# A change to a kernel

A Trainium2 kernel in raw Bass. Each change is traced through the code before it is run; then its result is given, and at the end why.

## The inputs

From the reference program:

~~~python
kernel_name = 'mk_prb_d2_jaxref_r8_1ea637'
~~~

The reference program's inputs, by name, type and shape:

~~~text
L0_attn_input_tensor: float32 [8, 512, 128]
L0_attn_in_proj_w: float32 [512, 128]
L0_attn_conv_w: float32 [256, 4]
L0_attn_conv_b: float32 [256]
L0_attn_x_proj_w: float32 [40, 256]
L0_attn_dt_proj_w: float32 [256, 8]
L0_attn_dt_proj_b: float32 [256]
L0_attn_A_log: float32 [256, 16]
L0_attn_D_skip: float32 [256]
L0_attn_out_proj_w: float32 [128, 256]
L0_attn_ln0_g: float32 [128]
L0_attn_ln0_b: float32 [128]
L0_attn_q_w: float32 [128, 128]
L0_attn_q_b: float32 [128]
L0_attn_k_w: float32 [128, 128]
L0_attn_k_b: float32 [128]
L0_attn_w_g: float32 [128, 1]
L0_attn_proj_w: float32 [128, 128]
L0_attn_proj_b: float32 [128]
L0_attn_fl_w: float32 [128, 128]
L0_attn_fl_b: float32 [128]
L0_attn_lni_g: float32 [128]
L0_attn_lni_b: float32 [128]
L0_attn_ln1_g: float32 [128]
L0_attn_ln1_b: float32 [128]
L0_attn_d1_w: float32 [512, 128]
L0_attn_d1_b: float32 [512]
L0_attn_d2_w: float32 [128, 512]
L0_attn_d2_b: float32 [128]
L0_attn_ln2_g: float32 [128]
L0_attn_ln2_b: float32 [128]
L0_ffn_W1: float32 [8, 128, 512]
L0_ffn_b1: float32 [8, 512]
L0_ffn_W2: float32 [8, 512, 128]
L0_ffn_b2: float32 [8, 128]
L0_ffn_Wr: float32 [128, 8]
L0_ffn_br: float32 [8]
L0_ffn_gamma: float32 [128]
L0_ffn_beta: float32 [128]
L1_attn_wq: float32 [1024, 128]
L1_attn_bq: float32 [1024]
L1_attn_wk: float32 [1024, 128]
L1_attn_bk: float32 [1024]
L1_attn_wv: float32 [1024, 128]
L1_attn_bv: float32 [1024]
L1_attn_wo: float32 [128, 1024]
L1_attn_bo: float32 [128]
L1_ffn_Wg: float32 [128, 8]
L1_ffn_bg: float32 [8]
L1_ffn_W1: float32 [8, 128, 512]
L1_ffn_W2: float32 [8, 512, 128]
L1_ffn_W3: float32 [8, 128, 512]
~~~

## The kernel

This version passes the check below. Parts that the changes do not touch are left out, as marked.

~~~python
from contextlib import ExitStack
import numpy as np
import concourse.bass as bass
from concourse import mybir
ALU = mybir.AluOpType
ACT = mybir.ActivationFunctionType
AX = mybir.AxisListType
F32 = mybir.dt.float32
BF16 = mybir.dt.bfloat16
U32 = mybir.dt.uint32
I32 = mybir.dt.int32
B, S, D = 8, 512, 128
P = 128
TILES = S // P
INNER = 2 * D
HALVES = INNER // P
STATES = 16
RANK = D // 16
TAPS = 4
PAD = TAPS - 1
HEADS, DK = 16, 64
PAIRS = HEADS // 2
EXPERTS = 8
HID = 4 * D
CHUNKS = HID // P
# ... lines 26 to 47 left out
        self.sem, self.per, self.unit = ctx.enter_context(nc.semaphore(name)), per, unit
    def at(self, b, k=None):
        k = self.per if k is None else k
        return b * (self.per * self.unit) + (2 * self.per + k) * self.unit
# ... lines 52 to 61 left out
        self.s_centred = Signal(ctx, nc, f"{name}_centred", 1)
# ... lines 63 to 66 left out
def build(nc, xT, weights, vecs, conv_rows, dt_w, a_log, moe_up, moe_gate, moe_down, experts,
          row_biases, cos, sin, identity, causal, row_of, in_u_w, outT):
    ctx = ExitStack()
    with ctx:
        def sb(name, shape, dt=F32):
            return ctx.enter_context(nc.sbuf_tensor(name, shape, dt))
# ... lines 73 to 76 left out
        def w(name, lo=0, n=P):
            at = WEIGHTS[name][0] + lo
            return W[:, at:at + n]
        def vec(name, k=0):
            at = VECS[name][0] + k
            return V_[:, at:at + 1]
# ... lines 83 to 89 left out
        ident = sb("ident", [P, P])
# ... lines 91 to 98 left out
        X = sb("X", [P, S])
        XN = sb("XN", [P, PAD + S])
        xn = XN[:, PAD:PAD + S]
        US = sb("US", [P, HALVES, S])
# ... lines 103 to 108 left out
        HC = sb("HC", [P, 2, HALVES, S])
        Y = sb("Y", [P, HALVES, S])
        S3 = sb("S3", [96, S], BF16)
        S3B = sb("S3B", [96, S], BF16)
        FT = sb("FT", [P, S])
# ... lines 114 to 116 left out
        M0 = sb("M0", [P, S])
        XNB = sb("XNB", [P, S])
        X2 = sb("X2", [P, S])
        XN2 = sb("XN2", [P, S])
        EW = sb("EW", [P, PICKS, EXPERT_COLS])
        REG = sb("REG", [P, 20, S])
        def reg(k):
            return REG[:, k, :]
        CX, CSQ, CR, H, QP, KP, Q, KN, LNI = (reg(k) for k in range(9))
# ... lines 126 to 129 left out
        V = REG[:, 0:8, :].rearrange("p (t h) s -> p t (h s)", t=TILES)
# ... lines 131 to 133 left out
        PT = REG[:, 16:18, :]
        O, OT = reg(18), reg(19)
# ... lines 136 to 147 left out
        FB, FC, FM = (ctx.enter_context(nc.psum_tensor(n, [P, S], F32)) for n in ("FB", "FC", "FM"))
        G = [ctx.enter_context(nc.psum_tensor(f"G{k}", [P, S], F32)) for k in range(5)]
        N_CONST = 15
        n_loads = 16 * N_CONST
        dve_passed, pool_passed, sp_passed = (ctx.enter_context(nc.semaphore(f"{e}_passed")) for e in ("dve", "pool", "sp"))
# ... lines 153 to 160 left out
        xn_done = signal("xn_done")
# ... lines 162 to 179 left out
        hc_mul = signal("hc_mul", STATES)
        y_add = signal("y_add", STATES)
        y_gate = signal("y_gate")
        m_mm = signal("m_mm")
        m0_d = signal("m0_d")
        xnb_d = signal("xnb_d")
# ... lines 186 to 216 left out
        yf_d = signal("yf_d", 5)
        l0f_d = signal("l0f_d", 2)
        x2_d = signal("x2_d")
        xn2_d = signal("xn2_d")
        v_mm, v_copy = signal("v_mm", 2 * TILES), signal("v_copy", 2 * TILES)
        pj_mm = signal("pj_mm", 2 * PAIRS)
        rot_d = signal("rot_d", 3 * 2 * PAIRS)
# ... lines 224 to 227 left out
        p_exp = signal("p_exp", HEADS * TILES)
        pt_mm = signal("pt_mm", HEADS * TILES)
        pt_copy = signal("pt_copy", HEADS * TILES)
# ... lines 231 to 234 left out
        ot_copy = signal("ot_copy", PAIRS)
# ... lines 236 to 245 left out
        sx_d = signal("sx_d", EXPERTS * CHUNKS)
        hh_d = signal("hh_d", EXPERTS * CHUNKS)
        dn_mm = signal("dn_mm", EXPERTS * CHUNKS)
        out_d = signal("out_d")
        n1 = Norm(ctx, nc, "norm_x", X[:, :], x_in, 1e-5, xn, FT[:, :], stats[:, 0, :, 0:TILES])
        n0 = Norm(ctx, nc, "norm_0", M0[:, :], m0_d, 1e-12, CX, CSQ, stats[:, 1, :, 0:TILES])
# ... lines 252 to 267 left out
        by_pool = [du_d, skip_y, y_add, y_gate, xnb_d, rope_d]
        by_sp = [x_in, xb_in, *ew_in, out_st, idx_rd]
        F_STEPS, T_STEPS = 29, EXPERTS * CHUNKS
        X_AFTER = {0: 1, 1: 2, 2: 3, 6: 4, 7: 5, 8: 6, 10: 7, 11: 8}
        T_USES = [("w", 0)]
        for e in range(EXPERTS):
            T_USES += [("c", CHUNKS * e + c) for c in range(CHUNKS)]
# ... lines 275 to 289 stand in the diff
                ("mean_i", "b", FM, (ni.s_centred, 1)), ("ss", "b", FM, (qk_root, 2)),
                ("spread_q", "b", FC, (qn_d, 1)), ("spread_k", "b", FB, (kn_d, 1)), ("spread_i", "b", FM, (lni_d, 1)),
                ("qw", "b", FC, (g_act, 1)), ("wb", "b", FB, (wb_d, 1)), ("u1", "f", FM, (u_silu, 2)),
                ("proj", "b", FB, (hsm_d, 1)), ("r0", "f", FM, (r_silu, 1)), ("fl", "b", FC, (m1_d, 1)),
                ("r1", "f", FM, (r_silu, 2)), ("mean_1", "b", FB, (n_1.s_centred, 1)),
                ("var_1", "b", FC, (n_1.s_root, 1)), ("bc", "f", FM, (bc_split, 2)), ("spread_1", "b", FB, (h2_d, 1)),
                ("dt", "f", FM, (dt_copy, 1)), ("d1_0", "b", FB, (d1_gelu, 1)), ("d1_1", "b", FC, (d1_gelu, 2)),
# ... lines 297 to 306 left out
        F_BANK = {key: bank for key, (of, bank, read) in F_USES.items()}
        n1.key, n0.key, ni.key, n_1.key, n_2.key, nf.key, nx.key = "x0i12fn"
        def read_before(key, of):
            keys = list(F_USES)
            for k in reversed(keys[:keys.index(key)]):
                if F_USES[k][0] in of and F_USES[k][1] is F_USES[key][1]:
                    return F_USES[k][0], F_USES[k][2]
            return None
        N_TILES = HEADS * TILES
# ... lines 316 to 321 stand in the diff
        uses = []
        def note_use(key, freed_by):
            ring_bank[key] = RING[len(uses) % len(RING)]
            ring_free[key] = uses[-len(RING)] if len(uses) >= len(RING) else None
            uses.append(freed_by)
        for m in range(2):
            note_use(("proj", m), (rot_d, 3 * m + 2))
        for n in range(AHEAD):
            note_use(("score", n), (p_exp, n + 1))
        for n in range(N_TILES):
            if n % PER_PAIR in PROJECT_AT and n // PER_PAIR + 1 < PAIRS:
                m = 2 * (n // PER_PAIR + 1) + PROJECT_AT.index(n % PER_PAIR)
# ... lines 334 to 339 stand in the diff
            phase_1(0, None, 1)
            phase_2(0, 1)
# ... lines 342 to 347 left out
        def each_step(b, t, f, filter_step, token_use, front_start):
            for kind, k in PHASE_1:
                if kind == "f" and b is not None:
                    filter_step(b, k, f)
                if kind == "t" and t is not None:
                    token_use(t, *T_USES[k])
                if kind == "x" and f is not None:
                    front_start(f, k, b)
        @block.sync
        def _(sp):
            for s in by_sp:
                s.head_start(sp)
            for dst, src in ((W[:, :], weights), (V_[:, :], vecs), (dt_lhs[:, :], dt_w), (a_neg[:, :, :], a_log),
                             (ident[:, :], identity), (causal_f, causal), (row_of_sb[:, :], row_of),
# ... lines 362 to 366 left out
            def load_x(b):
                sp.wait_ge(n1.s_centred.sem, n1.s_centred.at(b - 1))
                sp.dma_start(X[:, :], xT[b]).then_inc(x_in.sem, 16)
            def phase_1(b, t, f):
                if f is not None:
                    load_x(f)
                if b is not None:
                    sp.wait_ge(wo_mm.sem, wo_mm.at(b - 1))
                    sp.dma_start(XB, xT[b]).then_inc(xb_in.sem, 16)
                    for k in range(PICKS):
                        sp.wait_ge(e2_mm.sem, e2_mm.at(b - 1))
                        sp.sem_inc(sp_passed, 1)
                        sp.wait_ge(x2_d.sem, x2_d.at(b - 1))
                        sp.sem_inc(sp_passed, 1)
                        sp.wait_ge(rt_d.sem, rt_d.at(b, 7))
                        sp.sem_inc(sp_passed, 1)
                        e = sp.value_load(pick_i[0:1, k:k + 1], min_val=0, max_val=EXPERTS - 1)
                        sp.dma_start(EW[:, k, :], experts[bass.ds(e, 1), :, :].rearrange("a p c -> (a p) c")).then_inc(ew_in[k].sem, 16)
                    sp.sem_inc(idx_rd.sem, 1)
# ... lines 386 to 393 left out
        def _(pe):
# ... lines 395 to 397 left out
            pe.wait_ge(s_made, 12)
            pe.wait_ge(s_made_pool, 1)
# ... lines 400 to 407 stand in the diff
                return F_BANK[key]
            def mean(n, of, b, f):
                out = bank("mean_" + n.key, b, f)
                pe.wait_ge(n.ready.sem, n.ready.at(of))
                pe.matmul(out[:, :], avg[:, :], n.x, start=True, stop=True).then_inc(n.s_mean.sem, 1)
            def token_sums(out, col, x, weights):
                for t in range(TILES):
                    mm = pe.matmul(out[:, col + t:col + t + 1], x[:, t * P:(t + 1) * P], weights[:, 0:1], start=True, stop=True)
                return mm
            def spread(out, columns, t0=0):
                for t in range(TILES):
                    mm = pe.matmul(out[:, t * P:(t + 1) * P], columns[:, t0 + t:t0 + t + 1].to_broadcast([P, P]), ident[:, :],
# ... lines 420 to 429 left out
            def front_start(f, p, b):
# ... lines 431 to 436 left out
                elif p in (3, 4):
# ... lines 438 to 440 left out
                    for tap in range(TAPS):
                        mm = pe.matmul(out[:, :], conv_w[:, tap, h * P:(h + 1) * P], XN[:, tap:tap + S],
                                       start=tap == 0, stop=tap == TAPS - 1)
                    mm.then_inc(u_mm.sem, 1)
                elif p in (5, 6):
                    h = p - 5
                    out = bank(f"r{h}", b, f)
                    pe.matmul(out[:, :], w("in_res", h * P), xn, start=True, stop=True).then_inc(r_mm.sem, 1)
                elif p == 7:
                    out = bank("bc", b, f)
                    pe.wait_ge(u_silu.sem, u_silu.at(f))
                    for h in range(HALVES):
                        mm = pe.matmul(out[0:96, :], w("x_bc", h * 96, 96), US[:, h, :], start=h == 0, stop=h == 1)
                    mm.then_inc(bc_mm.sem, 1)
                elif p == 8:
                    out = bank("dt", b, f)
                    for h in range(HALVES):
                        mm = pe.matmul(out[0:RANK, :], w("x_dt", h * RANK, RANK), US[:, h, :], start=h == 0, stop=h == 1)
                    mm.then_inc(dt_mm.sem, 1)
            def front_delta(f, b):
                pe.wait_ge(dt_copy.sem, dt_copy.at(f))
                if b is not None:
                    pe.wait_ge(nx.s_root.sem, nx.s_root.at(b, 1))
                pe.matmul(FB[:, :], dt_lhs[:, 0:P], DT, start=True, stop=True).then_inc(dp_mm.sem, 1)
# ... lines 465 to 490 stand in the diff
                    pe.wait_ge(xm_d.sem, xm_d.at(b))
                    pe.matmul(out[0:1, 16:16 + EXPERTS], small[:, 0:1], w("router", 0, EXPERTS), start=True, stop=True).then_inc(lg_mm.sem, 1)
                    var(n0, b, b, f)
                elif p == 2:
                    spread_root(n0, b, b, f)
                elif p == 3:
                    q_bank, k_bank = bank("q", b, f), bank("k", b, f)
# ... lines 498 to 545 left out
                elif p == 14:
                    for c in range(2, CHUNKS):
                        pe.wait_ge(d1_gelu.sem, d1_gelu.at(b, c + 1))
                        mm = pe.matmul(F_BANK["d2"][:, :], w("d2", c * D), F1[:, c, :], start=False, stop=c == CHUNKS - 1)
                    mm.then_inc(d2_mm.sem, 1)
# ... lines 551 to 563 left out
            def expert_up(b, k, c0, f):
                pe.wait_ge(ew_in[k].sem, ew_in[k].at(b))
                for c in (c0, c0 + 1):
                    out = bank(f"up{k * CHUNKS + c}", b, f)
                    pe.matmul(out[:, :], EW[:, k, c * P:(c + 1) * P], XNB[:, :], start=True, stop=True).then_inc(e1_mm.sem, 1)
            def expert_down(b, k, c0, f):
                out = bank(f"down{k}", b, f) if c0 == 0 else F_BANK[f"down{k}"]
                for c in (c0, c0 + 1):
                    pe.wait_ge(e1_gelu.sem, e1_gelu.at(b, k * CHUNKS + c + 1))
                    mm = pe.matmul(out[:, :], EW[:, k, HID + c * D:HID + (c + 1) * D], F1[:, c, :],
                                   start=c == 0, stop=c == CHUNKS - 1)
                mm.then_inc(e2_mm.sem, 1)
            def token_use(b, kind, k):
                use = T_USES.index((kind, k))
                if use >= 2:
                    before, m = T_USES[use - 2]
                    read = xs_d if before == "w" else hh_d
                    pe.wait_ge(read.sem, read.at(b, m + 1))
                g = T_PAIR[(kind, k)]
                if kind == "w":
                    spread(G[g], gate_s[:, :, 48 + k]).then_inc(wt_mm.sem, 1)
                    return
                e, c = k // CHUNKS, k % CHUNKS
                if c == 0:
                    pe.wait_ge(xs_d.sem, xs_d.at(b, e + 1))
                pe.matmul(G[g][:, :], up_w[:, e, c * P:(c + 1) * P], XS[:, e % 2, :], start=True, stop=True)
                pe.matmul(G[g + 1][:, :], gate_w[:, e, c * P:(c + 1) * P], XS[:, e % 2, :], start=True, stop=True).then_inc(ug_mm.sem, 1)
                if k >= 2:
                    down(b, k - 2)
# ... lines 593 to 596 left out
            def gate(b):
                pe.wait_ge(out_d.sem, out_d.at(b - 1))
                pe.wait_ge(xn2_d.sem, xn2_d.at(b))
                for t in range(TILES):
                    mm = pe.matmul(G[4][:, t * 8:(t + 1) * 8], XN2[:, t * P:(t + 1) * P], w("gate", 0, EXPERTS), start=True, stop=True)
                mm.then_inc(gl_mm.sem, 1)
            def values_in(b):
# ... lines 604 to 611 stand in the diff
                    pe.wait_ge(freed[0].sem, freed[0].at(b, freed[1]))
                return ring_bank[key]
            def project(b, m):
                j, name = m // 2, ("wq", "wk")[m % 2]
                bank = take(b, ("proj", m))
                pe.matmul(bank[:, :], w(name, j * P), XN2[:, :], start=True, stop=True).then_inc(pj_mm.sem, 1)
            def score(b, n):
# ... lines 619 to 621 left out
                bank = take(b, ("score", n))
                if i == 0:
                    pe.wait_ge(rope_d.sem, rope_d.at(b, 2 * j + 2))
                pe.matmul(bank[:, 0:width], QK[lo:lo + DK, j % 2, 0, t * P:(t + 1) * P],
                          QK[lo:lo + DK, j % 2, 1, 0:width], start=True, stop=False)
                pe.matmul(bank[:, t * P:width], ident_bf[:, :], causal_bf[:, :], start=False, stop=True).then_inc(sc_mm.sem, 1)
            def turn(b, n):
                t = n % TILES
# ... lines 630 to 637 stand in the diff
            def weigh_values(b, n):
                j, i = n // PER_PAIR, n % PER_PAIR
                t, h = i % TILES, i // TILES
                pe.wait_ge(pt_copy.sem, pt_copy.at(b, n + 1))
# ... lines 642 to 644 left out
                for c in range(t + 1):
                    mm = pe.matmul(G[3][:, col:col + DK], PT[:, n % 2, c * P:(c + 1) * P],
                                   V[:, c, j * P + h * DK:j * P + (h + 1) * DK], start=c == 0, stop=c == t)
# ... lines 648 to 656 stand in the diff
                pe.matmul(G[4][:, :], w("wo", j * D), OT, start=j == 0, stop=j == PAIRS - 1,
                          skip_group_check=True).then_inc(wo_mm.sem, 1)
            def phase_1(b, t, f):
                if t is not None:
                    pe.wait_ge(p_exp.sem, p_exp.at(t))
                    pe.wait_ge(x3_d.sem, x3_d.at(t))
                    pe.wait_ge(gt_d.sem, gt_d.at(t))
                each_step(b, t, f, filter_step, token_use, front_start)
                if t is not None:
                    down(t, T_STEPS - 2)
                    down(t, T_STEPS - 1)
# ... lines 668 to 700 stand in the diff
                for p in range(9):
# ... lines 702 to 709 stand in the diff
            for s in by_act:
                s.head_start(act)
# ... lines 712 to 714 left out
            def square(n, b):
                act.wait_ge(n.s_centred.sem, n.s_centred.at(b))
                act.activation(n.square, n.centred, ACT.Square).then_inc(n.s_square.sem, 1)
            def front_start(f, p, b):
# ... lines 719 to 721 left out
                elif p in (3, 4):
                    h = p - 3
                    if h == 0:
                        act.wait_ge(y_gate.sem, y_gate.at(f - 1))
                    act.wait_ge(u_mm.sem, u_mm.at(f, h + 1))
                    act.activation(US[:, h, :], F_BANK[f"u{h}"][:, :], ACT.Silu, bias=vec("conv_b", h)).then_inc(u_silu.sem, 1)
                elif p in (5, 6):
                    h = p - 5
                    act.wait_ge(r_mm.sem, r_mm.at(f, h + 1))
                    act.activation(SR[:, h, :], F_BANK[f"r{h}"][:, :], ACT.Silu).then_inc(r_silu.sem, 1)
            def softplus(b, part):
                if part == 0:
                    act.wait_ge(scan_d.sem, scan_d.at(b - 1))
                    act.wait_ge(ug_mm.sem, ug_mm.at(b - 2))
                    for h, bank in ((0, FB), (1, FC)):
                        act.wait_ge(dp_mm.sem, dp_mm.at(b, h + 1))
                        act.activation(D1[:, h, :], bank[:, :], ACT.Abs, bias=vec("dt_b", h)).then_inc(soft.sem, 1)
                    act.wait_ge(soft.sem, soft.at(b, 2))
                    act.activation(D1[:, :, :], D1[:, :, :], ACT.Exp, scale=-1.0).then_inc(soft.sem, 1)
                else:
                    act.wait_ge(wide_d.sem, wide_d.at(b, 2))
                    act.activation(DELTA[:, :, :], DELTA[:, :, :], ACT.Ln).then_inc(soft.sem, 1)
            def front_step(b, n):
                if n == 0:
                    act.wait_ge(delta_d.sem, delta_d.at(b))
                if n >= 2:
                    act.wait_ge(scan_d.sem, scan_d.at(b, n - 1))
                for h in range(HALVES):
                    act.activation(DA[:, n % 2, h, 1:S], DELTA[:, h, 1:S], ACT.Exp,
                                   scale=a_neg[:, h, n:n + 1]).then_inc(da_exp.sem, 1)
            def filter_step(b, p, f):
# ... lines 753 to 761 left out
                elif p == 2:
                    act.wait_ge(rt_d.sem, rt_d.at(b, 3))
                    act.activation(small[0:1, 16:24], small[0:1, 8:16], ACT.Exp, bias=small[0:1, 5:6], accum_out=small[0:1, 6:7]).then_inc(rt_act.sem, 1)
                elif p == 4:
                    act.wait_ge(rt_d.sem, rt_d.at(b, 8))
                    act.activation(small[0:1, 38:40], small[0:1, 24:26], ACT.Exp, bias=small[0:1, 7:8], accum_out=small[0:1, 36:37]).then_inc(rt_act.sem, 1)
# ... lines 768 to 770 left out
                elif p == 6:
                    act.wait_ge(gu_d.sem, gu_d.at(b, 1))
                    act.activation(YF, F_BANK["qw"][:, :], ACT.Square, accum_out=small[:, 43:44]).then_inc(g_act.sem, 1)
                elif p in (9, 15, 23, 26):
                    square({9: n_1, 15: n_2, 23: nf, 26: nx}[p], b)
                elif p in (12, 13):
                    for c in (2 * (p - 12), 2 * (p - 12) + 1):
                        act.wait_ge(d1_mm.sem, d1_mm.at(b, c + 1))
                        act.activation(F1[:, c, :], F_BANK[f"d1_{c}"][:, :], ACT.Gelu, bias=vec("d1_b", c)).then_inc(d1_gelu.sem, 1)
                elif p in (18, 19, 20, 21):
                    k, c0 = (p - 18) // 2, 2 * ((p - 18) % 2)
                    for c in (c0, c0 + 1):
                        n = k * CHUNKS + c
                        act.wait_ge(e1_mm.sem, e1_mm.at(b, n + 1))
                        if k:
                            act.wait_ge(e2_mm.sem, e2_mm.at(b, c // 2 + 1))
                        at = HID + CHUNKS * D + c
                        act.activation(F1[:, c, :], F_BANK[f"up{n}"][:, :], ACT.Gelu, bias=EW[:, k, at:at + 1]).then_inc(e1_gelu.sem, 1)
            def token_use(b, kind, n):
                if kind == "c":
                    act.wait_ge(ug_mm.sem, ug_mm.at(b, n + 1))
                    if n >= 2:
                        act.wait_ge(hh_d.sem, hh_d.at(b, n - 1))
                    act.activation(SL[:, n % 2, :], G[T_PAIR[(kind, n)]][:, :], ACT.Tanh, scale=0.5).then_inc(sl_act.sem, 1)
            def gate(b):
                act.wait_ge(gt_d.sem, gt_d.at(b, 7))
                act.activation(gate_s[:, :, 26:27], gate_s[:, :, 25:26], ACT.Exp).then_inc(gt_act.sem, 1)
# ... lines 798 to 804 stand in the diff
                act.wait_ge(nm_d.sem, nm_d.at(b, n + 1))
                if n >= 2:
# ... lines 807 to 809 left out
                act.activation(PR[:, n % 2, 0:width], ring_bank[("score", n)][:, 0:width], ACT.Exp, scale=DK ** -0.5,
                               bias=maxes[:, j % 2, 1, i:i + 1], accum_out=rows[:, j % 2, 0, i:i + 1]).then_inc(p_exp.sem, 1)
            def copy_turned(b, n):
# ... lines 813 to 816 left out
                act.activation(PT[:, n % 2, 0:width], G[2][:, 0:width], ACT.Copy).then_inc(pt_copy.sem, 1)
            def copy_out(b, j):
# ... lines 819 to 825 stand in the diff
                if f is not None:
                    softplus(f, 0)
                values_in(b, 0, 4)
                gate(b)
                if f is not None:
                    softplus(f, 1)
                values_in(b, 4, 2 * TILES)
                exponentials(b, 0)
# ... lines 834 to 844 stand in the diff
                if f is not None:
                    act.wait_ge(da_exp.sem, da_exp.at(f))
                    act.wait_ge(du_d.sem, du_d.at(f))
                act.activation(XNF, XN2[:, :], ACT.Copy).then_inc(xnf_d.sem, 1)
# ... lines 849 to 857 left out
        def _(dve):
# ... lines 859 to 865 left out
            dve.tensor_copy(ident_bf[:, :], ident[:, :]).then_inc(s_made, 1)
            dve.tensor_copy(causal_bf[:, :], causal_f).then_inc(s_made, 1)
            dve.tensor_copy(pick[:, :, :], row_of_sb[:, :].unsqueeze(2).to_broadcast([96, 2 * STATES, P])).then_inc(s_made, 1)
# ... lines 869 to 897 left out
            def front_start(f, p, b):
                if p == 0:
                    dve.wait_ge(xnb_d.sem, xnb_d.at(f - 1))
# ... lines 901 to 904 left out
                elif p == 2:
                    dve.wait_ge(n1.s_spread.sem, n1.s_spread.at(f))
                    dve.tensor_tensor(xn, xn, F_BANK["spread_x"][:, :], ALU.mult).then_inc(xn_done.sem, 1)
# ... lines 908 to 920 left out
                    dve.tensor_copy(S3[64:96, :], R1[64:96, :]).then_inc(bc_split.sem, 1)
                elif p == 8:
# ... lines 923 to 932 stand in the diff
                dve.wait_ge(wide_d.sem, wide_d.at(b, 1))
                dve.scalar_tensor_tensor(D1[:, :, :], DELTA[:, :, :], -1.0, D1[:, :, :], ALU.add, ALU.subtract).then_inc(wide_d.sem, 1)
                dve.wait_ge(wide_d.sem, wide_d.at(b, 2))
                dve.wait_ge(relu_d.sem, relu_d.at(b))
                dve.tensor_tensor(HS[:, :, :], HS[:, :, :], D1[:, :, :], ALU.subtract).then_inc(wide_d.sem, 1)
            def softplus_end(b):
                dve.wait_ge(soft.sem, soft.at(b, 4))
                dve.wait_ge(wide_d.sem, wide_d.at(b, 3))
                dve.tensor_tensor(DELTA[:, :, :], HS[:, :, :], DELTA[:, :, :], ALU.add).then_inc(delta_d.sem, 1)
            def front_step(b, n, part):
                if part == 0:
                    dve.wait_ge(b_mm.sem, b_mm.at(b, n + 1))
                    if n == 0:
                        dve.wait_ge(du_d.sem, du_d.at(b))
                    dve.tensor_tensor(D1[:, :, :], DU[:, :, :], FB[:, :].unsqueeze(1).to_broadcast([P, HALVES, S]), ALU.mult).then_inc(db_mul.sem, 1)
                elif part == 1:
                    dve.wait_ge(db_mul.sem, db_mul.at(b, n + 1))
                    dve.wait_ge(da_exp.sem, da_exp.at(b, 2 * n + 2))
                    dve.tensor_tensor_scan(HS[:, :, :].rearrange("p h s -> p (h s)"), DA[:, n % 2, :, :].rearrange("p h s -> p (h s)"),
                                           D1[:, :, :].rearrange("p h s -> p (h s)"), 0.0, ALU.mult, ALU.add).then_inc(scan_d.sem, 1)
                else:
                    dve.wait_ge(scan_d.sem, scan_d.at(b, n + 1))
                    dve.wait_ge(c_mm.sem, c_mm.at(b, n + 1))
                    if n >= 2:
                        dve.wait_ge(y_add.sem, y_add.at(b, n - 1))
                    elif n == 0:
# ... lines 959 to 970 stand in the diff
                    dve.wait_ge(xm_d.sem, xm_d.at(b, 1))
                    dve.tensor_scalar(small[:, 0:1], small[:, 1:2], 1.0 / S, None, ALU.mult).then_inc(xm_d.sem, 1)
                elif p == 1:
                    root(n0, b)
                    dve.wait_ge(lg_mm.sem, lg_mm.at(b))
                    dve.tensor_tensor(small[0:1, 8:16], F_BANK["var_0"][0:1, 16:24], row_bias[0:1, 0:8], ALU.add).then_inc(rt_d.sem, 1)
# ... lines 977 to 982 left out
                elif p == 3:
                    dve.wait_ge(qsq_d.sem, qsq_d.at(b))
                    dve.tensor_scalar(QP, F_BANK["q"][:, :], vec("q_b"), None, ALU.add).then_inc(qp_d.sem, 1)
                    dve.wait_ge(ksq_d.sem, ksq_d.at(b))
                    dve.tensor_scalar(KP, F_BANK["k"][:, :], vec("k_b"), None, ALU.add).then_inc(kp_d.sem, 1)
# ... lines 988 to 1053 left out
                elif p == 18:
                    dve.wait_ge(xb_in.sem, xb_in.at(b))
                    dve.wait_ge(l0a_d.sem, l0a_d.at(b, 2))
                    dve.tensor_tensor(L0A, L0A, XB, ALU.add).then_inc(l0a_d.sem, 1)
# ... lines 1058 to 1062 left out
                    dve.tensor_scalar(small[:, 34:35], EW[:, 0, at:at + 1], w0, None, ALU.mult).then_inc(yf_d.sem, 1)
                    dve.wait_ge(yf_d.sem, yf_d.at(b, 1))
                    dve.scalar_tensor_tensor(small[:, 35:36], EW[:, 1, at:at + 1], w1, small[:, 34:35], ALU.mult, ALU.add).then_inc(yf_d.sem, 1)
                    dve.wait_ge(yf_d.sem, yf_d.at(b, 2))
                    dve.tensor_scalar(YF, XNB[:, :], small[:, 35:36], None, ALU.add).then_inc(yf_d.sem, 1)
                elif p in (20, 22):
                    k = (p - 20) // 2
                    dve.wait_ge(yf_d.sem, yf_d.at(b, 3 + k))
                    dve.wait_ge(e2_mm.sem, e2_mm.at(b, 2 * k + 2))
                    dve.scalar_tensor_tensor(YF, F_BANK["down0"][:, :], small[:, 32 + k:33 + k], YF, ALU.mult, ALU.add).then_inc(yf_d.sem, 1)
                elif p == 25:
                    affine(nf, b, YF, vec("gamma"), vec("beta"), l0f_d)
                    dve.wait_ge(l0f_d.sem, l0f_d.at(b))
                    dve.wait_ge(l0a_d.sem, l0a_d.at(b))
                    dve.tensor_tensor(X2[:, :], YF, L0A, ALU.add).then_inc(x2_d.sem, 1)
                elif p == 28:
                    dve.wait_ge(nx.s_spread.sem, nx.s_spread.at(b))
                    dve.tensor_tensor(XN2[:, :], nx.centred, F_BANK["spread_n"][:, :], ALU.mult).then_inc(xn2_d.sem, 1)
            def token_use(b, kind, n):
                g = T_PAIR[(kind, n)]
                if kind == "w":
                    dve.wait_ge(wt_mm.sem, wt_mm.at(b, n + 1))
                    if n >= 2:
                        dve.wait_ge(ug_mm.sem, ug_mm.at(b, CHUNKS * (n - 1)))
                    if n == 0:
                        dve.wait_ge(xnf_d.sem, xnf_d.at(b))
                    dve.tensor_tensor(XS[:, n % 2, :], XNF, G[g][:, :], ALU.mult).then_inc(xs_d.sem, 1)
                    return
                dve.wait_ge(sl_act.sem, sl_act.at(b, n + 1))
                dve.scalar_tensor_tensor(SL[:, n % 2, :], SL[:, n % 2, :], 1.0, G[g][:, :], ALU.add, ALU.mult).then_inc(sx_d.sem, 1)
                if n >= 4:
                    dve.wait_ge(dn_mm.sem, dn_mm.at(b, n - 3))
                dve.wait_ge(sx_d.sem, sx_d.at(b, n + 1))
                dve.scalar_tensor_tensor(HH[:, n % 4, :], SL[:, n % 2, :], 0.5, G[g + 1][:, :], ALU.mult, ALU.mult).then_inc(hh_d.sem, 1)
            def token_end(b):
                dve.wait_ge(out_st.sem, out_st.at(b - 1))
                dve.wait_ge(dn_mm.sem, dn_mm.at(b))
                dve.tensor_tensor(OUT, X3, G[4][:, :], ALU.add).then_inc(out_d.sem, 1)
            def gate_top(b):
# ... lines 1102 to 1104 left out
                dve.tensor_tensor(gs[:, :, 0:8], G[4][:, 0:32].rearrange("p (t e) -> p t e", e=8),
                                  row_bias[:, 8:16].unsqueeze(1).to_broadcast([P, TILES, 8]), ALU.add).then_inc(gt_d.sem, 1)
                dve.wait_ge(gt_d.sem, gt_d.at(b, 1))
                dve.sem_inc(dve_passed, 1)
# ... lines 1109 to 1111 left out
                dve.sem_inc(dve_passed, 1)
# ... lines 1113 to 1118 left out
            def gate_weights(b):
                gs = gate_s
                dve.wait_ge(gt_act.sem, gt_act.at(b))
                dve.tensor_scalar(gs[:, :, 24:25], gs[:, :, 26:27], 1.0, None, ALU.add).then_inc(gt_d.sem, 1)
# ... lines 1123 to 1133 left out
                dve.tensor_tensor(gs[:, :, 48:56], gs[:, :, 32:40], gs[:, :, 40:48], ALU.add).then_inc(gt_d.sem, 1)
            def rotate(b, m):
                j, bias = m // 2, ("bq", "bk")[m % 2]
                x = ring_bank[("proj", m)]
                if m:
                    dve.wait_ge(rope_d.sem, rope_d.at(b, m))
                dve.wait_ge(pj_mm.sem, pj_mm.at(b, m + 1))
# ... lines 1141 to 1146 stand in the diff
                width = (i % TILES + 1) * P
                dve.wait_ge(sc_mm.sem, sc_mm.at(b, n + 1))
                dve.tensor_reduce(maxes[:, j % 2, 0, i:i + 1], ring_bank[("score", n)][:, 0:width], AX.X, ALU.max).then_inc(mx_d.sem, 1)
                dve.wait_ge(mx_d.sem, mx_d.at(b, n + 1))
                dve.tensor_scalar(maxes[:, j % 2, 1, i:i + 1], maxes[:, j % 2, 0, i:i + 1], -DK ** -0.5, None, ALU.mult).then_inc(nm_d.sem, 1)
            def divide(b, j):
                dve.wait_ge(p_exp.sem, p_exp.at(b, PER_PAIR * (j + 1)))
# ... lines 1154 to 1156 left out
                dve.wait_ge(pv_mm.sem, pv_mm.at(b, PER_PAIR * (j + 1)))
                dve.wait_ge(rec_d.sem, rec_d.at(b, j + 1))
                dve.tensor_tensor(O.rearrange("p (t h d) -> p t h d", t=TILES, h=2),
                                  G[3][:, :].rearrange("p (t h d) -> p t h d", t=TILES, h=2),
                                  rows[:, j % 2, 1, :].rearrange("p (h t) -> p t h", h=2).unsqueeze(3).to_broadcast([P, TILES, 2, DK]),
                                  ALU.mult).then_inc(o_d.sem, 1)
            def phase_1(b, t, f):
                each_step(b, t, f, filter_step, token_use, front_start)
# ... lines 1165 to 1175 stand in the diff
                largest(b, 0)
                largest(b, 1)
                for n in range(N_TILES):
                    j, i = n // PER_PAIR, n % PER_PAIR
                    if n + 2 < N_TILES:
# ... lines 1181 to 1183 left out
                    if i in PROJECT_AT and j + 1 < PAIRS:
                        rotate(b, 2 * (j + 1) + PROJECT_AT.index(i))
                    if f is not None and i % 4 > 0:
# ... lines 1187 to 1194 stand in the diff
                dve.scalar_tensor_tensor(X3, G[4][:, :], vec("bo"), X2[:, :], ALU.add, ALU.add).then_inc(x3_d.sem, 1)
                dve.wait_ge(x3_d.sem, x3_d.at(b, 1))
                dve.tensor_tensor(X3, X3, XN2[:, :], ALU.add).then_inc(x3_d.sem, 1)
# ... lines 1198 to 1209 stand in the diff
            for s in by_pool:
                s.head_start(pool)
# ... lines 1212 to 1217 stand in the diff
                for h in range(HALVES):
                    pool.tensor_scalar(Y[:, h, :], US[:, h, :], vec("D_skip", h), None, ALU.mult).then_inc(skip_y.sem, 1)
# ... lines 1220 to 1224 left out
            def front_step(b, n):
                if n == 0:
                    pool.wait_ge(skip_y.sem, skip_y.at(b))
                else:
                    pool.wait_ge(y_add.sem, y_add.at(b, n))
                pool.wait_ge(hc_mul.sem, hc_mul.at(b, n + 1))
                pool.tensor_tensor(Y[:, :, :], Y[:, :, :], HC[:, n % 2, :, :], ALU.add).then_inc(y_add.sem, 1)
            def front_end(b):
# ... lines 1233 to 1242 stand in the diff
                    pool.wait_ge(sc_mm.sem, sc_mm.at(b, PER_PAIR * (j - 1)))
                pool.wait_ge(rot_d.sem, rot_d.at(b, 3 * m + 3))
                pool.tensor_tensor(QK[:, j % 2, m % 2, :], ROT, ROT2, ALU.add).then_inc(rope_d.sem, 1)
            def phase_1(b, t, f):
                pass
            def phase_2(b, f):
                if f is not None:
# ... lines 1250 to 1327 left out
~~~

## The check

Each version is built for the chip and then run in the instruction-level simulator with its race detector on. The run must end, and the outputs must be finite and agree with the reference within bounds. A version can fail by a data race, a semaphore race, a deadlock, NaN or inf, wrong values, a read of memory that it has not written, or a refusal by the build. The simulator fills memory that was never written with NaN and refuses most reads of bytes that still belong to an earlier tile. The race detector takes semaphore waits and drains, with what follows from them, as order. Queue order serves between TensorE's matmuls and transposes, except in the row-tile case below; on another engine it does not order a compute instruction's write after an earlier compute instruction's read, whatever the distance. It also counts as data races, when nothing orders them, two engines on one PSUM bank and 32-partition quadrant, reads included; two matmuls from different row tiles of one tiling mode into one bank and quadrant; and two Pool instructions in which different Q7 cores both read or both write the same 16 partitions, the cores being counted from each operand's start partition. A wait on an engine's compute instruction covers its earlier compute instructions. Most reads of SBUF or PSUM bytes last written under another tensor's name are refused, padding included.

## Change 1, to the kernel above

~~~diff
--- before.py
+++ after.py
@@ -275,15 +275,16 @@
             if e + 1 < EXPERTS:
                 T_USES.insert(-1, ("w", e + 1))
         T_PAIR = {use: 2 * (u % 2) for u, use in enumerate(T_USES)}
-        PHASE_1 = [("x", 0)]
+        PHASE_1 = [("x", 0), ("t", 0), ("t", 1)]
         for p in range(F_STEPS):
             PHASE_1.append(("f", p))
-            PHASE_1 += [("t", u) for u in range(p * len(T_USES) // F_STEPS, (p + 1) * len(T_USES) // F_STEPS)]
+            PHASE_1 += [("t", u) for u in range(2 + p * (len(T_USES) - 2) // F_STEPS, 2 + (p + 1) * (len(T_USES) - 2) // F_STEPS)]
             if p in X_AFTER:
                 PHASE_1.append(("x", X_AFTER[p]))
         F_USES = {}
         for key, of, bank, read in (
-                ("mean_x", "f", FM, (n1.s_centred, 1)), ("mean_0", "b", FB, (n0.s_centred, 1)),
+                ("mean_x", "f", FM, (n1.s_centred, 1)), ("mamba", "b", FC, (m0_d, 1)),
+                ("mean_0", "b", FB, (n0.s_centred, 1)),
                 ("var_x", "f", FM, (n1.s_root, 1)), ("var_0", "b", FC, (rt_d, 1)),
                 ("spread_x", "f", FM, (xn_done, 1)), ("spread_0", "b", FB, (h_d, 1)),
                 ("u0", "f", FM, (u_silu, 1)), ("q", "b", FC, (qp_d, 1)), ("k", "b", FB, (kp_d, 1)),
@@ -316,6 +317,8 @@
         PER_PAIR = 2 * TILES
         AHEAD = 3
         RING = [G[0], G[1], FM]
+        V_BANK = [G[2], G[3], G[0], G[1]]
+        OUT_AT = 2
         PROJECT_AT = (0, 2)
         turn_free = {}
         ring_bank, ring_free = {}, {}
@@ -334,6 +337,9 @@
                 note_use(("proj", m), (rot_d, 3 * m + 2))
             if n + AHEAD < N_TILES:
                 note_use(("score", n + AHEAD), (p_exp, n + AHEAD + 1))
+            if n % PER_PAIR == OUT_AT and n > PER_PAIR:
+                note_use(("out", n // PER_PAIR - 1), (ot_copy, n // PER_PAIR))
+        note_use(("out", PAIRS - 1), (ot_copy, PAIRS))
         block = ctx.enter_context(nc.Block())
         def laps(eng, front, phase_1, phase_2):
             front(0)
@@ -400,8 +406,11 @@
             def bank(key, b, f):
                 before = read_before(key, ("b" if b is not None else "") + ("f" if f is not None else ""))
                 if before is None:
-                    last = m0_d if F_BANK[key] is FM else hc_mul
-                    pe.wait_ge(last.sem, last.at(b if b is not None else f - 1))
+                    s = b if b is not None else f - 1
+                    if F_BANK[key] is FM:
+                        pe.wait_ge(p_exp.sem, p_exp.at(s - 1))
+                    else:
+                        pe.wait_ge(hc_mul.sem, hc_mul.at(s))
                 else:
                     of, (read, k) = before
                     pe.wait_ge(read.sem, read.at(b if of == "b" else f, k))
@@ -465,26 +474,26 @@
                 if b is not None:
                     pe.wait_ge(xn2_d.sem, xn2_d.at(b))
                 pe.matmul(FC[:, :], dt_lhs[:, P:INNER], DT, start=True, stop=True).then_inc(dp_mm.sem, 1)
-            def front_step(b, n):
+            def front_b(b, n):
                 if n:
                     pe.wait_ge(db_mul.sem, db_mul.at(b, n))
                 else:
                     pe.wait_ge(bc_split.sem, bc_split.at(b))
                     pe.wait_ge(relu_d.sem, relu_d.at(b, 1))
                 pe.matmul(FB[:, :], pick[:, n, :], S3[:, :], start=True, stop=True).then_inc(b_mm.sem, 1)
+            def front_c(b, n):
                 if n:
                     pe.wait_ge(hc_mul.sem, hc_mul.at(b, n))
                 else:
                     pe.wait_ge(relu_d.sem, relu_d.at(b))
                 pe.matmul(FC[:, :], pick[:, STATES + n, :], S3[:, :], start=True, stop=True).then_inc(c_mm.sem, 1)
-            def front_end(b):
-                pe.wait_ge(y_gate.sem, y_gate.at(b))
-                pe.wait_ge(p_exp.sem, p_exp.at(b - 1))
-                for h in range(HALVES):
-                    mm = pe.matmul(FM[:, :], w("out_proj", h * D), Y[:, h, :], start=h == 0, stop=h == 1)
-                mm.then_inc(m_mm.sem, 1)
             def filter_step(b, p, f):
                 if p == 0:
+                    out = bank("mamba", b, f)
+                    pe.wait_ge(y_gate.sem, y_gate.at(b))
+                    for h in range(HALVES):
+                        mm = pe.matmul(out[:, :], w("out_proj", h * D), Y[:, h, :], start=h == 0, stop=h == 1)
+                    mm.then_inc(m_mm.sem, 1)
                     mean(n0, b, b, f)
                 elif p == 1:
                     out = bank("var_0", b, f)
@@ -604,8 +613,10 @@
                 for n in range(2 * TILES):
                     if n >= 4:
                         pe.wait_ge(v_copy.sem, v_copy.at(b, n - 3))
+                    elif n >= 2:
+                        pe.wait_ge(rot_d.sem, rot_d.at(b, 3 * (n - 2) + 2))
                     t, c = n // 2, n % 2
-                    pe.matmul(G[n % 4][:, :], XN2[:, t * P:(t + 1) * P], w("wv", c * S, S), start=True, stop=True).then_inc(v_mm.sem, 1)
+                    pe.matmul(V_BANK[n % 4][:, :], XN2[:, t * P:(t + 1) * P], w("wv", c * S, S), start=True, stop=True).then_inc(v_mm.sem, 1)
             def take(b, key):
                 freed = ring_free[key]
                 if freed is not None:
@@ -630,8 +641,6 @@
                 pe.wait_ge(p_exp.sem, p_exp.at(b, n + 1))
                 if n:
                     pe.wait_ge(pt_copy.sem, pt_copy.at(b, n))
-                if n % PER_PAIR == 2 and n > PER_PAIR:
-                    pe.wait_ge(ot_copy.sem, ot_copy.at(b, n // PER_PAIR))
                 for c in range(t + 1):
                     mm = pe.transpose(G[2][:, c * P:(c + 1) * P], PR[:, n % 2, c * P:(c + 1) * P], ident[:, :])
                 mm.then_inc(pt_mm.sem, 1)
@@ -648,9 +657,9 @@
                 mm.then_inc(pv_mm.sem, 1)
             def turn_out(b, j):
                 pe.wait_ge(o_d.sem, o_d.at(b, j + 1))
-                pe.wait_ge(pt_copy.sem, pt_copy.at(b, min(PER_PAIR * (j + 1) + 2, N_TILES)))
+                bank = take(b, ("out", j))
                 for t in range(TILES):
-                    mm = pe.transpose(G[2][:, t * P:(t + 1) * P], O[:, t * P:(t + 1) * P], ident[:, :])
+                    mm = pe.transpose(bank[:, t * P:(t + 1) * P], O[:, t * P:(t + 1) * P], ident[:, :])
                 mm.then_inc(ot_mm.sem, 1)
             def project_out(b, j):
                 pe.wait_ge(ot_copy.sem, ot_copy.at(b, j + 1))
@@ -668,33 +677,34 @@
             def phase_2(b, f):
                 if f is not None:
                     front_delta(f, b)
+                pe.wait_ge(xn2_d.sem, xn2_d.at(b))
+                for m in range(2):
+                    project(b, m)
                 gate(b)
                 values_in(b)
                 pe.wait_ge(v_copy.sem, v_copy.at(b))
                 pe.wait_ge(gt_d.sem, gt_d.at(b, 1))
                 pe.wait_ge(yf_d.sem, yf_d.at(b))
-                for m in range(2):
-                    project(b, m)
                 for n in range(AHEAD):
                     score(b, n)
                 for n in range(N_TILES):
                     j, i = n // PER_PAIR, n % PER_PAIR
-                    if i == 2 and j:
-                        turn_out(b, j - 1)
                     turn(b, n)
-                    if i == 3 and j:
+                    if i == OUT_AT + 2 and j:
                         project_out(b, j - 1)
                     if f is not None and i % 4 == 0:
-                        front_step(f, 2 * j + i // 4)
+                        front_b(f, 2 * j + i // 4)
+                    if f is not None and i % 4 == 2:
+                        front_c(f, 2 * j + i // 4)
                     if i in PROJECT_AT and j + 1 < PAIRS:
                         project(b, 2 * (j + 1) + PROJECT_AT.index(i))
                     if n + AHEAD < N_TILES:
                         score(b, n + AHEAD)
+                    if i == OUT_AT and j:
+                        turn_out(b, j - 1)
                     if n:
                         weigh_values(b, n - 1)
                 weigh_values(b, N_TILES - 1)
-                if f is not None:
-                    front_end(f)
                 turn_out(b, PAIRS - 1)
                 project_out(b, PAIRS - 1)
             def front(b):
@@ -702,8 +712,8 @@
                     front_start(b, p, None)
                 front_delta(b, None)
                 for n in range(STATES):
-                    front_step(b, n)
-                front_end(b)
+                    front_b(b, n)
+                    front_c(b, n)
             laps(pe, front, phase_1, phase_2)
         @block.scalar
         def _(act):
@@ -798,7 +808,7 @@
             def values_in(b, n0, n1):
                 for n in range(n0, n1):
                     act.wait_ge(v_mm.sem, v_mm.at(b, n + 1))
-                    act.activation(V[:, n // 2, (n % 2) * S:(n % 2 + 1) * S], G[n % 4][:, :], ACT.Copy).then_inc(v_copy.sem, 1)
+                    act.activation(V[:, n // 2, (n % 2) * S:(n % 2 + 1) * S], V_BANK[n % 4][:, :], ACT.Copy).then_inc(v_copy.sem, 1)
             def exponentials(b, n):
                 j, i = n // PER_PAIR, n % PER_PAIR
                 width = (i % TILES + 1) * P
@@ -819,7 +829,7 @@
                 act.wait_ge(ot_mm.sem, ot_mm.at(b, j + 1))
                 if j:
                     act.wait_ge(wo_mm.sem, wo_mm.at(b, j))
-                act.activation(OT, G[2][:, :], ACT.Identity, bias=vec("bv", j)).then_inc(ot_copy.sem, 1)
+                act.activation(OT, ring_bank[("out", j)][:, :], ACT.Identity, bias=vec("bv", j)).then_inc(ot_copy.sem, 1)
             def phase_1(b, t, f):
                 each_step(b, t, f, filter_step, token_use, front_start)
             def phase_2(b, f):
@@ -834,11 +844,11 @@
                 exponentials(b, 1)
                 for n in range(N_TILES):
                     j, i = n // PER_PAIR, n % PER_PAIR
-                    if i == 2 and j:
-                        copy_out(b, j - 1)
                     copy_turned(b, n)
                     if n + 2 < N_TILES:
                         exponentials(b, n + 2)
+                    if i == OUT_AT and j:
+                        copy_out(b, j - 1)
                     if f is not None and i % 4 == 0:
                         front_step(f, 2 * j + i // 4)
                 copy_out(b, PAIRS - 1)
@@ -923,10 +933,11 @@
                     dve.wait_ge(bc_split.sem, bc_split.at(f))
                     dve.wait_ge(dt_mm.sem, dt_mm.at(f))
                     dve.tensor_copy(DT, F_BANK["dt"][0:RANK, :]).then_inc(dt_copy.sem, 1)
-            def softplus(b):
+            def softplus_relu(b):
                 for h, bank in ((0, FB), (1, FC)):
                     dve.wait_ge(soft.sem, soft.at(b, h + 1))
                     dve.tensor_scalar(HS[:, h, :], bank[:, :], vec("dt_b", h), 0.0, ALU.add, ALU.max).then_inc(relu_d.sem, 1)
+            def softplus(b):
                 dve.wait_ge(out_d.sem, out_d.at(b - 2))
                 dve.wait_ge(soft.sem, soft.at(b, 3))
                 dve.tensor_scalar(DELTA[:, :, :], D1[:, :, :], 1.0, None, ALU.add).then_inc(wide_d.sem, 1)
@@ -959,12 +970,13 @@
                         dve.wait_ge(y_add.sem, y_add.at(b - 1))
                         dve.wait_ge(dn_mm.sem, dn_mm.at(b - 2))
                     dve.tensor_tensor(HC[:, n % 2, :, :], HS[:, :, :], FC[:, :].unsqueeze(1).to_broadcast([P, HALVES, S]), ALU.mult).then_inc(hc_mul.sem, 1)
-            def front_end(b):
-                dve.wait_ge(m_mm.sem, m_mm.at(b))
-                dve.tensor_tensor(M0[:, :], xn, FM[:, :], ALU.add).then_inc(m0_d.sem, 1)
             def filter_step(b, p, f):
                 if p == 0:
                     dve.wait_ge(wo_mm.sem, wo_mm.at(b - 1))
+                    dve.wait_ge(xnb_d.sem, xnb_d.at(b))
+                    dve.wait_ge(m_mm.sem, m_mm.at(b))
+                    dve.tensor_tensor(M0[:, :], XNB[:, :], F_BANK["mamba"][:, :], ALU.add).then_inc(m0_d.sem, 1)
+                    dve.wait_ge(m0_d.sem, m0_d.at(b))
                     centre(n0, b)
                     dve.wait_ge(xnb_d.sem, xnb_d.at(b))
                     dve.tensor_reduce(small[:, 1:2], XNB[:, :], AX.X, ALU.add).then_inc(xm_d.sem, 1)
@@ -1141,6 +1153,7 @@
                 dve.scalar_tensor_tensor(ROT3[:, :], x[:, :], vec(bias, j), sin_t[:, :], ALU.add, ALU.mult).then_inc(rot_d.sem, 1)
                 dve.scalar_tensor_tensor(ROT, x[:, :], vec(bias, j), cos_t[:, :], ALU.add, ALU.mult).then_inc(rot_d.sem, 1)
                 dve.wait_ge(rot_d.sem, rot_d.at(b, 3 * m + 1))
+                dve.sem_inc(dve_passed, 1)
                 dve.stream_shuffle(ROT2, ROT3[:, :], [k ^ 1 for k in range(32)]).then_inc(rot_d.sem, 1)
             def largest(b, n):
                 j, i = n // PER_PAIR, n % PER_PAIR
@@ -1165,11 +1178,13 @@
                 if t is not None:
                     token_end(t)
             def phase_2(b, f):
+                rotate(b, 0)
+                if f is not None:
+                    softplus_relu(f)
+                rotate(b, 1)
                 if f is not None:
                     softplus(f)
                 gate_top(b)
-                for m in range(2):
-                    rotate(b, m)
                 if f is not None:
                     softplus_end(f)
                 gate_weights(b)
@@ -1187,8 +1202,6 @@
                         front_step(f, 2 * j + i // 4, i % 4 - 1)
                 divide(b, PAIRS - 1)
                 if f is not None:
-                    front_end(f)
-                if f is not None:
                     dve.wait_ge(da_exp.sem, da_exp.at(f))
                     dve.wait_ge(du_d.sem, du_d.at(f))
                 dve.wait_ge(wo_mm.sem, wo_mm.at(b))
@@ -1198,12 +1211,12 @@
             def front(b):
                 for p in range(9):
                     front_start(b, p, None)
+                softplus_relu(b)
                 softplus(b)
                 softplus_end(b)
                 for n in range(STATES):
                     for part in range(3):
                         front_step(b, n, part)
-                front_end(b)
             laps(dve, front, phase_1, phase_2)
         @block.gpsimd
         def _(pool):
@@ -1212,6 +1225,10 @@
             pool.wait_ge(s_const, n_loads)
             pool.tensor_tensor(conv_w[:, TAPS - 1, :], conv_w[:, TAPS - 1, :], in_u, ALU.mult).then_inc(s_made_pool, 1)
             def front_start(b):
+                pool.wait_ge(yf_d.sem, yf_d.at(b - 1))
+                pool.wait_ge(xn_done.sem, xn_done.at(b))
+                pool.sem_inc(pool_passed, 1)
+                pool.tensor_copy(XNB[:, :], xn).then_inc(xnb_d.sem, 1)
                 pool.wait_ge(m_mm.sem, m_mm.at(b - 1))
                 pool.wait_ge(u_silu.sem, u_silu.at(b))
                 pool.sem_inc(pool_passed, 1)
@@ -1233,10 +1250,6 @@
                 pool.wait_ge(y_add.sem, y_add.at(b))
                 pool.wait_ge(r_silu.sem, r_silu.at(b))
                 pool.tensor_tensor(Y[:, :, :], Y[:, :, :], SR[:, :, :], ALU.mult).then_inc(y_gate.sem, 1)
-                pool.wait_ge(yf_d.sem, yf_d.at(b - 1))
-                pool.wait_ge(xn_done.sem, xn_done.at(b))
-                pool.sem_inc(pool_passed, 1)
-                pool.tensor_copy(XNB[:, :], xn).then_inc(xnb_d.sem, 1)
             def add_rotated(b, m):
                 j = m // 2
                 if j >= 2:
~~~

### Trace

1. The diff in order.
 - PHASE_1: token uses 0 and 1 move ahead of filter step 0.
 - F_USES: adds "mamba" in FC, read by m0_d.
 - Ring constants: adds V_BANK [G2,G3,G0,G1], OUT_AT, and "out" entries in RING [G0,G1,FM].
 - `bank`: FM's first wait becomes p_exp; FB and FC keep hc_mul.
 - PE: front_step splits into front_b and front_c; front_end goes, and its out_proj matmuls move to filter step 0 (FC, m_mm).
 - PE phase 2: projects 0 and 1 go before gate; turn_out uses the ring; project_out moves to i==4.
 - ACT: V_BANK, ring bank in copy_out, copy_out later.
 - DVE: softplus_relu is split off, rotates come first, M0 moves into filter step 0 reading XNB, front_end is removed, and a dve_passed increment is added.
 - Pool: the XNB copy moves from front_end to front_start.

2. Ring order. The note order per n is proj, score, out. PE issues project, score, turn_out, which matches. At n=10: proj 5 takes proj 4's bank, score 13 takes score 11's, and out 0 takes score 12's bank after p_exp 13. Can ACT supply that? ACT at n=10 runs copy_turned(10), exponentials(12), copy_out(0), so p_exp 13 precedes the wait on ot_mm 1. At n=11 score 14 takes proj 5's bank after rot_d 17; DVE rotates 5 at n=10. At n=13 score 16 waits ot_copy 1. No cycle. There are 88 uses in all: out 7 is index 87, bank G0, freed by out 6 (ot_copy 7).

3. Handover to phase 1. Score 63 is index 86, in FM; `pe.wait_ge(p_exp.sem, p_exp.at(s - 1))` with s=b covers it for mean_x. G0 held out 7. Token use 0 writes G0 after x3_d.at(t), which follows `dve.wait_ge(wo_mm.sem, wo_mm.at(b))`, which follows ot_copy. Closed.

4. Start of phase 2. Projects 0 and 1 write G0 and G1 with no ring wait. The last token uses are 38 (G0,G1) and 39 (G2,G3). PE ends phase 1 with `down(t, T_STEPS - 1)`, which reads HH; its wait is in left-out lines, but hh_d is its producer. Value 2 goes to G0 after rot_d 2, value 3 to G1 after rot_d 5; each rotate increments three times and the first two read the bank. Those counts are right.

5. Can the early rotates hang? DVE rotate(1) waits rope_d 1 from Pool. Pool's front_start waits yf_d(b), xn_done(f), m_mm(b) and u_silu(f), all satisfied in phase 1. rotate(1) also stood before softplus_end earlier, so du_d adds no new dependency there. PE gate precedes values, so gate_top gets gl_mm. ACT's values 0..3 need only rot_d 5. No cycle shows.

6. mamba and M0. FC's first use waits hc_mul.at(b). `pe.wait_ge(y_gate.sem, y_gate.at(b))` guards Y. var_0 in FC waits m0_d. M0 reads XNB after xnb_d.at(b); xn may meanwhile be rewritten for f, guarded by `dve.wait_ge(xnb_d.sem, xnb_d.at(f - 1))`. Pool rewrites Y after m_mm.at(b-1), and XNB after yf_d.at(b-1). Closed.

7. The removed waits. Old DVE front_end had `dve.wait_ge(m_mm.sem, m_mm.at(b))`, hence y_gate, hence all of Pool's y_add. Old xnb_d also came after y_gate, so DVE's wait on it at x step 0 carried the same fact. Now xnb_d is incremented at the front of Pool's work, before the y_adds. Does anything rely on y_add being finished before filter step 0?

8. Pool reads HC in `pool.tensor_tensor(Y[:, :, :], Y[:, :, :], HC[:, n % 2, :, :], ALU.add)`. For steps 14 and 15 no DVE write of HC in the same lap follows, so the in-lap wait `y_add.at(b, n - 1)` stops at count 14 (n=15), which is Pool's step 13. What else writes HC's bytes? Before the first HC write of a lap, DVE waits `dn_mm.at(b - 2)`. dn_mm counts the down matmuls, which read HH, and `HC` is [P,2,HALVES,S], four rows of S, just as `HH[:, n % 4, :]` has four. That wait has a purpose only if HH lies over HC. HH's definition is in left-out lines, so the alias is inferred, but strongly.

9. Run lap b=1, t=0. DVE: x 0 waits xnb_d(1), early in Pool's queue. Token use 0 is ("w",0). Use 1 is ("c",0): it waits sl_act 1 and sx_d 1, and n<4 gives no dn_mm wait. It then writes HH[:,0], which is HC[:,0,0,:] under the alias. The m_mm wait stands in filter step 0, after both uses. So must Pool step 14's read of HC[:,0] be finished?

10. Search for another chain. sl_act follows ug_mm, and PE before it waited p_exp, x3_d, gt_d and xs_d. None descends from y_add 15. The PE wait on y_gate is in filter step 0, behind the tokens. ACT's y_gate wait is in x step 3. DVE's end of phase 2 waits da_exp, du_d, wo_mm; du_d is Pool work that precedes the y_adds. The last rope_d is for m=15, projected at n=50, so it cannot cover step 14, whose hc_mul comes at n=59. The old placement had use 1 after f 1 and behind m_mm, so this edge is new in being absent.

11. Other aliases at the same spot: XS over D1 (ACT waits `ug_mm.at(b - 2)` before writing D1) is safe, since DVE has waited scan_d. X3 over DELTA is suggested by the out_d.at(b-2) wait; du_d and da_exp still guard it. G banks are ordered by x3_d.

12. Weighing: ring, values, M0 and Pool placement close. The finding is a DVE write of HH row 0 while Pool's last reads of HC have no ordering to it, first met in the phase 1 of lap 1. The Trainium skill says engines run independently and synchronise only by semaphores, so nothing else supplies the order. The remaining doubt is the unseen definition of HH and the hidden x step 0 lines. The forecast is a data race.

Verdict before the run: it fails with a data race (chance of passing: 27 in 100).

### Result

The version failed with a data race.

~~~text
RaceCondition: Single-core race (core 0)
WRITE(HC) without proper synchronization with prior op READ(HC) which is Pool instruction #62, but this WRITE is only synchronized with Pool instructions through #61.
Prior Instruction I-11163 :  PL TensorTensor wait:S[hc_mul]>=63 out=[dt.float32@Y_set:[[1024, 128], [1, 1024]]] in=[dt.float32@Y_set:[[1024, 128], [1, 1024]], dt.float32@HC_set:[[2048, 128], [1, 1024]]] op=AluOpType.add  update:S[y_add]++1
Current Instruction I-8271 : DVE TensorScalarPtr wait:S[sx_d]>=R[DVE_tmp_8266] out=[dt.float32@HC_set:[[2048, 128], [1, 512]]] in=[dt.float32@HS_set:[[1024, 128], [1, 512]], 0.5, dt.float32@G3_set:[[512, 128], [1, 512]]] op0=AluOpType.mult reverse0=False op1=AluOpType.mult reverse1=False apply_transpose=False is_tensor_scalar_addr=False is_scalar_tensor_tensor=True is_tensor_tensor_scan=False negate_second_output=False  update:S[hh_d]++1
~~~

## Trying a fix

Steps 9 and 10 found this. Pool #62 is lap 1's step 14 (`hc_mul` 16+32+15 = 63), reading HC's first half; the DVE write is use 1's `HH` row 0. DVE lacks the last `y_add` counts; waiting before `each_step` covers both halves ahead of every token use.

~~~diff
--- before.py
+++ after.py
@@ -1175,4 +1175,6 @@
                                   ALU.mult).then_inc(o_d.sem, 1)
             def phase_1(b, t, f):
+                if b is not None:
+                    dve.wait_ge(y_add.sem, y_add.at(b))
                 each_step(b, t, f, filter_step, token_use, front_start)
                 if t is not None:
~~~

Pool's sixteenth `y_add` of lap b needs only `hc_mul` counts that DVE has already issued, so the wait should not form a cycle. It orders HC's reads before all `HH` writes, and a final phase with b None would inherit the preceding lap's wait. The early token uses could still meet another alias in a left-out definition, but XS, SL and the G banks have printed chains. A pass is likely. Chance of passing: 84 in 100.

The patched version passed the check.

The run confirms that the wait removes the race and forms no deadlock; the patched version was not run on a chip. It cures the fault. Count 16 ahead of x step 0 and token use 0 is earlier than needed; DVE's `token_use`, before the first `HH` write, is another place. The forecast's "needs only `hc_mul` counts" is false: Pool also waits `y_add.at(b, n)`. That argument, and the one about a final phase with b None, also rest on lines of Pool's `phase_2` and of `laps` that are left out.

## Why change 1 failed

The deciding rule is that another engine's read must be waited for before its bytes are overwritten. It comes from the check's message; the Trainium skill's architecture page says that engines synchronise only through semaphores.

In the kernel that passed, use 1 came after filter step 1, and DVE's wait on `m_mm` in `front_end` and the late `xnb_d` protected the write. A chip may corrupt Y; not run.

The trace in hindsight. The forecast of a data race was right. Step 9 decided it, with step 8's count of 14. Step 10's search for another chain also recounts: m=15 is projected at n=50 and step 14's `hc_mul` comes at n=59.

Step 8 rested on the left-out definition of HH, inferred from the `dn_mm` wait before the HC write; the message settles that, since the write is printed as `HC_set`. Step 11's overlays of XS and X3 remain inferred, as does the order of step 4's last `down`. The patched version's pass shows no second fault behind the first.

To carry over. When work, a wait or an increment is moved or removed, check which waits used to imply that another engine's last reads were finished, and follow each buffer, under every name that shares its bytes, to its last reader on each other engine.
